# A change to a kernel

A Trainium2 kernel in raw Bass. Each change is traced through the code before it is run; then its result is given, and at the end why.

## The inputs

From the reference program:

~~~python
kernel_name = 'mk_flamingo_gated_d1_seqx_r4_1dc17b'
~~~

The reference program's inputs, by name, type and shape:

~~~text
x: float32 [4, 1024, 256]
ctx_1024: float32 [4, 77, 256]
g_xattn: float32 [1]
g_ffn: float32 [1]
L0_xattn_Wq: float32 [256, 256]
L0_xattn_bq: float32 [256]
L0_xattn_Wk: float32 [256, 256]
L0_xattn_bk: float32 [256]
L0_xattn_Wv: float32 [256, 256]
L0_xattn_bv: float32 [256]
L0_xattn_Wo: float32 [256, 256]
L0_xattn_bo: float32 [256]
L0_ffn_w_router: float32 [256, 8]
L0_ffn_w1: float32 [8, 256, 1024]
L0_ffn_b1: float32 [8, 1024]
L0_ffn_w2: float32 [8, 1024, 256]
L0_ffn_b2: float32 [8, 256]
~~~

## The kernel

This version passes the check below. Parts that the changes do not touch are left out, as marked.

~~~python
import math
from contextlib import ExitStack
import concourse.bass as bass
from concourse import mybir
F32 = mybir.dt.float32
F16 = mybir.dt.float16
BF16 = mybir.dt.bfloat16
I32 = mybir.dt.int32
U32 = mybir.dt.uint32
ALU = mybir.AluOpType
ACT = mybir.ActivationFunctionType
AX = mybir.AxisListType
P = 128
BATCH, SEQ, D = 4, 1024, 256
KEYS = 77
HEADS = 16
DH = D // HEADS
E = 8
HID = 1024
TOKENS = BATCH * SEQ
LN_EPS = 1e-5
KC = D // P
HC = HID // P
PAIR = 2 * P
PAIRS = TOKENS // PAIR
# ... lines 26 to 31 left out
PCH = -(-SCORES // P)
# ... lines 33 to 35 left out
ROWS_HELD = 3
SHIFTS = KEYS + 2 * P
# ... lines 38 to 43 left out
SLOTS = 256
SB = SLOTS // P
FULL_TILES = TOKENS * 2 // SLOTS - (E - 1)
SMALL_TILES = (TOKENS * 2 - FULL_TILES * SLOTS) // P + E - 1
MAX_TILES = FULL_TILES + SMALL_TILES
# ... lines 49 to 54 stand in the diff
RUNS = 2 * E
REGION = TOKENS + SLOTS
ROUTED = E * REGION + SLOTS
ROW = D + E + 1
W_SCALE = 64.0
LENDING = slice(E - 3, E)
def chunk_heads(c):
    first = P * c // KEYS
# ... lines 63 to 70 left out
def ready(eng, sem, item, per=1, part=None):
    value = item * per + (per if part is None else part)
    if isinstance(value, int) and value <= 0:
        return
    eng.wait_ge(sem, value)
def settled(eng, sem, item, per=1, part=None):
# ... lines 77 to 86 left out
def pipeline(even, odd, first=-2):
# ... lines 88 to 90 left out
def setup_phase(nc, t, k):
    banks = k.banks
    with ExitStack() as ctx:
        def sb(name, shape, dt=F32):
            return ctx.enter_context(nc.sbuf_tensor(name, shape, dt))
        def sem(name):
            return ctx.enter_context(nc.semaphore(name))
# ... lines 98 to 112 left out
        xn_t = (k.xn_t, k.xn_t_1)
# ... lines 114 to 118 left out
        made = sem("made")
# ... lines 120 to 130 left out
        with nc.Block() as block:
# ... lines 132 to 201 left out
            def _(pool):
# ... lines 203 to 206 left out
                pool.affine_select(out=k.ident[:], in_=k.ident[:], compare_op=ALU.not_equal, fill=1.0, base=0,
                                   pattern=[[-1, P]], channel_multiplier=1).then_inc(made, 1)
                pool.affine_select(out=k.before[:], in_=k.ones[:], compare_op=ALU.is_gt, fill=0.0, base=0,
                                   pattern=[[1, P]], channel_multiplier=-1).then_inc(made, 1)
                pool.affine_select(out=head_mask[:], in_=head_mask[:], compare_op=ALU.is_ge, fill=0.0, base=0,
                                   pattern=[[-DH, P // DH]], channel_multiplier=1).then_inc(made, 1)
# ... lines 213 to 216 left out
                pool.wait_ge(made, 6)
                pool.affine_select(out=head_mask[:], in_=head_mask[:], compare_op=ALU.is_ge, fill=0.0, base=DH - 1,
                                   pattern=[[DH, P // DH]], channel_multiplier=-1).then_inc(made, 1)
                pool.iota(iota_i[:], pattern=[[1, E]], base=0, channel_multiplier=0).then_inc(made, 1)
                pool.iota(iota_j[:], pattern=[[1, LATE_TILES]], base=0, channel_multiplier=0).then_inc(made, 1)
                pool.iota(k.token_no[:], pattern=[[P, TOKENS // P]], base=0, channel_multiplier=1).then_inc(made, 1)
# ... lines 223 to 233 stand in the diff
                pool.memset(k.prob[:, :, SCORES:PCH * P], 0.0).then_inc(made, 1)
                pool.memset(k.shift, 0.0).then_inc(k.shift_made, 1)
                pool.wait_ge(k.shift_made, 1)
                pool.affine_select(out=k.shift, in_=k.shift, compare_op=ALU.not_equal, fill=1.0, base=P,
                                   pattern=[[-1, SHIFTS]], channel_multiplier=1).then_inc(k.shift_made, 1)
                def factors(j):
                    pool.wait_ge(k.stats1, 4 * (j + 1))
                    pool.tensor_scalar(k.var_eps[:, j], k.mv[:, j, :, 1:2], LN_EPS, None, ALU.add).then_inc(k.factors1, 1)
                    pool.tensor_scalar(k.neg_mean[:, j], k.mv[:, j, :, 0:1], -1.0, None, ALU.mult).then_inc(k.factors1, 1)
# ... lines 243 to 248 left out
                pool.affine_select(out=k.spread_top[0:HEADS], in_=k.spread_top[0:HEADS], compare_op=ALU.is_ge, fill=0.0,
                                   base=0, pattern=[[1, PCH * P]], channel_multiplier=-KEYS).then_inc(top_made, 1)
# ... lines 251 to 258 left out
                pool.affine_select(out=k.spread_top[0:HEADS], in_=k.spread_top[0:HEADS], compare_op=ALU.is_ge, fill=0.0,
                                   base=KEYS - 1, pattern=[[-1, PCH * P]], channel_multiplier=KEYS).then_inc(top_made, 1)
# ... lines 261 to 404 left out
def main_phase(nc, t, k, out, routed):
    S, T, V = k.banks[:, 0:4], k.banks[:, 4:7], k.banks[:, 7]
    PROJ, TURN, NORM, ROUTE = (S[:, i] for i in range(4))
    MAX_T = T[:, 2, PAIR:PAIR + P // 2].bitcast(BF16)
    n_bias = E * HC
    NT = LATE_TILES
# ... lines 411 to 417 stand in the diff
        def sb(name, shape, dt=F32):
            return ctx.enter_context(nc.sbuf_tensor(name, shape, dt))
        def sem(name):
            return ctx.enter_context(nc.semaphore(name))
        x_in, prob, row, pos, scat, x_in_ld = k.x_in, k.prob, k.row, k.pos, k.scat, k.x_in_ld
        q_hi, q_lo, x_norm, xn_t = k.q_hi, k.q_lo, k.x_norm, k.xn_t
# ... lines 424 to 431 stand in the diff
        den = sb("den", [P, 2, HEADS])
        offset = sb("offset", [P, 2, 1])
# ... lines 434 to 446 stand in the diff
        tiles_i = sb("tiles_i", [P, 2, E], I32)
        run_length = sb("run_length", [P, 2, E])
# ... lines 449 to 470 left out
        h_hi_flat = prob[:].rearrange("p i n -> p (i n)").bitcast(F16)
        h_lo_flat = k.v_area[:].bitcast(F16)
# ... lines 473 to 479 stand in the diff
        place = sb("place", [P, 2, E])
        placed = sb("placed", [P, 2, 2, E])
        x_res_ld = [sem(f"x_res_ld{i}") for i in range(2)]
        x2_st = [sem(f"x2_st{i}") for i in range(2)]
        v_hi_sb, v_lo_sb, chunk_ps, chunk_act, chunk_dve = (
            sem(n) for n in ("v_hi_sb", "v_lo_sb", "chunk_ps", "chunk_act", "chunk_dve"))
        stats1, factors1, norm1, xt_ps, xt_sb, q_ps, q_sb, q_lo_sb = (
            k.stats1, k.factors1, k.norm1, k.xt_ps, k.xt_sb, k.q_ps, k.q_sb, k.q_lo_sb)
        score_ps, top_ps, x2t_ps, pt_ps, av_ps, logit_ps, ot_ps, wo_ps, rank_ps = (
            sem(n) for n in ("score_ps", "top_ps", "x2t_ps", "pt_ps", "av_ps", "logit_ps", "ot_ps", "wo_ps", "rank_ps"))
        top_t_sb, x2t_sb, pt_sb, prob_abs, ot_sb, router_exp, w_hi, norm2 = (
            sem(n) for n in ("top_t_sb", "x2t_sb", "pt_sb", "prob_abs", "ot_sb", "router_exp", "w_hi", "norm2"))
# ... lines 492 to 498 stand in the diff
        EARLY_OPS = 15
        b2_ld = sem("b2_ld")
        row_ld, meta_ld, meta_in = k.row_ld, k.meta_ld, k.meta_in
        row_hi, row_lo = sem("row_hi"), sem("row_lo")
        added = [sem(f"added{i}") for i in range(2)]
        small_ld, small_meta_ld = ([[sem(f"{n}{i}{b}") for b in range(2)] for i in range(2)]
                                   for n in ("small_ld", "small_meta_ld"))
        small_added = [sem(f"small_added{i}") for i in range(2)]
        hid_ps, hid_sb, h_hi_sb, h_lo_sb = (sem(n) for n in ("hid_ps", "hid_sb", "h_hi_sb", "h_lo_sb"))
        y_ps, y_bias, y_sb, meta_sb = (sem(n) for n in ("y_ps", "y_bias", "y_sb", "meta_sb"))
        def expert(eng, tile):
            if isinstance(tile, int) and tile < EARLY_TILES:
                eng.wait_ge(early_plan, EARLY_OPS)
            if isinstance(tile, int) and tile == EARLY_TILES:
                eng.wait_ge(plan, PLAN_OPS)
            return eng.value_load(k.expert_of[0:1, bass.ds(tile, 1)], min_val=0, max_val=E - 1)
# ... lines 515 to 519 left out
        late_meta = top[:].rearrange("p i n -> p (i n)")[:, 0:2 * SB * (E + 1)].rearrange(
            "p (j b n) -> p j b n", j=2, b=SB)
        def meta_of(j, pj):
            if isinstance(j, int) and j in OWN_META:
                return meta[:, j] if j < 4 else late_meta[:, j - 4]
            return meta[:, pj]
# ... lines 526 to 531 stand in the diff
        def chunk_parts(turn):
            bank, chunks = CHUNK_BANKS[turn]
# ... lines 534 to 542 left out
        def layer_halves(j, half):
            hi, lo = ((k.w1_hi, k.w1_lo), (k.w2_hi, k.w2_lo))[j % 2]
# ... lines 545 to 547 left out
        with nc.Block() as block:
            @block.sync
            def _(sp):
# ... lines 551 to 570 left out
                def load_small(t):
                    before = t - 2 if t < FULL_TILES + 2 else t - 4
                    p, h, b = small_turn(t)
                    if t == FULL_TILES:
                        sp.wait_ge(k.pads, 16 * (E + 1))
# ... lines 576 to 580 left out
                    sp.dma_start(meta_in[:, p, b], routed[bass.ds(at, P), D:ROW]).then_inc(small_meta_ld[p][b], 16)
                def step(m, par):
                    j, mj, pj = item(m, par, 2)
                    if tile_exists(j):
                        load_tile(j, pj)
# ... lines 586 to 595 stand in the diff
                for i in range(ROWS_HELD):
                    sp.wait_ge(scat[i], 64 * len(range(i, EARLY_PAIRS, ROWS_HELD)))
                load_rows(sp, k, routed, 0, 0)
                even(PAIRS)
                odd(PAIRS)
# ... lines 601 to 608 stand in the diff
                even(PAIRS + 2)
# ... lines 610 to 613 left out
                for i in range(ROWS_HELD):
                    sp.wait_ge(scat[i], 64 * len(range(i, PAIRS, ROWS_HELD)))
                sp.wait_ge(plan, PLAN_OPS)
                tile_pipeline(sp, step, EARLY_TILES - 2)
                for i in range(2):
                    sp.wait_ge(added[i], 16 * SB * len(range(i, FULL_TILES, 2)))
                    sp.wait_ge(small_added[i], 16 * len(range(FULL_TILES + 1 - i, MAX_TILES, 2)))
            @block.gpsimd
            def _(pool):
# ... lines 623 to 634 left out
                def even(j):
# ... lines 636 to 643 left out
                    if follows(j + 2):
                        norm_factors(0, stats1, factors1, norm1, j + 2)
                        ready(pool, xt_ps, j + 1)
                        for tile in range(2):
                            pool.tensor_scalar(x_norm[:, tile], x_in[:, j % 2, tile], neg_mean[:, 0, tile, 0:1],
                                               rstd[:, 0, tile, 0:1], ALU.add, ALU.mult).then_inc(norm1, 1)
                def odd(j):
                    if exists(j - 4):
                        scatter_rows(j - 4)
# ... lines 653 to 663 stand in the diff
                    ready(pool, row_sb, j, 3, 1)
                    pool.tensor_tensor(row[:, held, :, D:D + E], weighed[:, :, 0], weighed[:, :, 1], ALU.add)\
                        .then_inc(row_sb, 1)
                    ready(pool, row_sb, j, 3)
                    ready(pool, row_hi, j)
                    ready(pool, row_lo, j)
                    settled(pool, places, j, PLACE_OPS, 4)
                    for tile in range(2):
                        for choice in range(2):
                            pool.indirect_dma_start(
                                routed[:, :], bass.IndirectOffsetOnAxis(ap=pos[:, held, tile, choice:choice + 1], axis=0),
                                row[:, held, tile], None).then_inc(scat[held], 16)
# ... lines 676 to 723 left out
                scatter_rows(PAIRS - 2)
# ... lines 725 to 730 stand in the diff
                copy_meta(5, 2, 1)
                tile_pipeline(pool, step, 3)
            @block.scalar
            def _(act):
# ... lines 735 to 739 left out
                def high_values():
                    for half in range(2):
                        act.wait_ge(k.v_done, half + 1)
                        to, values = value_halves(half, k.v_hi)
                        act.activation(to, values, ACT.Copy).then_inc(v_hi_sb, 1)
# ... lines 745 to 756 left out
                def exponentials(i):
                    ready(act, av_ps, i - 1)
                    for g, (first, n) in enumerate(CHUNK_GROUPS):
                        ready(act, pt_ps, i, 3, g + 1)
                        act.activation(prob_t[:, first:first + n, :].rearrange("p c n -> p (c n)"), T[:, g, 0:n * P],
                                       ACT.Exp, scale=DH ** -0.5).then_inc(pt_sb, 1)
                def copy_normalised(j):
                    ready(act, xt_ps, j)
                    ready(act, q_ps, j - 1)
                    act.activation(xn_t[:].rearrange("p c n -> p (c n)"), NORM, ACT.Copy).then_inc(xt_sb, 1)
                def high_half(j, half):
                    hi, lo, staged = layer_halves(j, half)
                    ready(act, stage_ld[half], j, 16)
# ... lines 770 to 786 stand in the diff
                    for c in range(KC):
                        act.activation(attn_t[:, c], TURN[:, c * PAIR:(c + 1) * PAIR], ACT.Identity,
                                       bias=k.bias_t[:, n_bias + 2 * KC + c:n_bias + 2 * KC + c + 1])\
# ... lines 790 to 797 stand in the diff
                    for c in range(q * PER, (q + 1) * PER):
                        ins = act.activation(hid[:, c], H[:, q, c % PER * SLOTS:(c % PER + 1) * SLOTS],
                                             ACT.Gelu_apprx_tanh, bias=k.bias_t[:, bass.ds(e * HC + c, 1)],
                                             scale=1.0 / W_SCALE)
                    ins.then_inc(hid_sb, 1)
# ... lines 803 to 810 left out
                experts = {}
# ... lines 812 to 866 left out
                last = TILES - 1
# ... lines 868 to 894 stand in the diff
                top_halves = top[:].rearrange("p i n -> p (i n)").bitcast(BF16).rearrange(
# ... lines 896 to 898 left out
                def top_scores(i):
                    ready(dve, prob_abs, i)
                    ready(dve, top_ps, i - 2)
                    dve.tensor_reduce(top_part(i, 0), prob[:, i % 2, 0:SCORES].rearrange("p (h k) -> p h k", k=KEYS),
                                      AX.X, ALU.max).then_inc(top_sb, 1)
                def split_top(i, a):
                    ready(dve, top_sb, i, 3, a)
                    dve.tensor_tensor(top_part(i, a), top_part(i, a - 1), top_halves[:, i % 2, a - 1, :, 1],
                                      ALU.subtract).then_inc(top_sb, 1)
# ... lines 908 to 926 left out
                def low_half(j, half):
                    hi, lo, staged = layer_halves(j, half)
                    ready(dve, w_hi, j, 2, half + 1)
                    dve.scalar_tensor_tensor(lo, staged, W_SCALE, hi, ALU.mult, ALU.subtract).then_inc(w_lo, 1)
                def route(j, part, wait=None):
                    if part == 1:
# ... lines 933 to 947 stand in the diff
                            dve.max_index(best_i[:, tile], best[:, tile], logits[:, tile]).then_inc(router, 1)
# ... lines 949 to 967 stand in the diff
                    ready(dve, res_bo, j)
                    dve.scalar_tensor_tensor(x.rearrange("p t d -> p (t d)"), PROJ, k.gates[:, 0:1],
                                             x.rearrange("p t d -> p (t d)"), ALU.mult, ALU.add)\
                        .then_inc(x2_sb, 1)
                def row_statistics(j):
                    ready(dve, x2_sb, j)
                    for tile in range(2):
                        statistics(1, stats2, x_res[:, j % 2], j, tile)
# ... lines 976 to 987 stand in the diff
                        dve.tensor_reduce(pos[:, j % ROWS_HELD], placed[:], AX.X, ALU.add).then_inc(places, 1)
                    dve.tensor_tensor(k.seen[:], k.seen[:], chosen[:, 1], ALU.add).then_inc(places, 1)
                def choose(j):
                    route(j, 2, 1)
                    route(j, 4, 3)
                    route(j, 5)
                    route(j, 7, 6)
                    route(j, 8, 7)
# ... lines 996 to 1003 stand in the diff
                    dve.tensor_copy(count_i[:, 0], ROUTE[:, 2 * E:3 * E]).then_inc(early_plan, 1)
                def plan_early():
                    dve.wait_ge(xt_ps, PAIRS)
                    dve.tensor_tensor(upto, k.tile_no[:, 0:RUNS].unsqueeze(2).to_broadcast([P, RUNS, RUNS]),
                                      k.tile_no[:, 0:RUNS].unsqueeze(1).to_broadcast([P, RUNS, RUNS]), ALU.is_ge)\
# ... lines 1009 to 1014 left out
                    dve.tensor_tensor(early_upto, upto[:, 0:E, 0:E], early_full[:].unsqueeze(1).to_broadcast([P, E, E]),
                                      ALU.mult).then_inc(early_plan, 1)
# ... lines 1017 to 1038 left out
                    dve.scalar_tensor_tensor(k.row_of[:, 0:EARLY_TILES], k.tile_no[:, 0:EARLY_TILES], float(SLOTS),
                                             early_skipped[:, 0:EARLY_TILES], ALU.mult, ALU.add).then_inc(early_plan, 1)
                def split_hidden(j, pj, q):
                    part = slice(q * PER, (q + 1) * PER)
                    ready(dve, hid_sb, j, HID_BANKS, q + 1)
                    ready(dve, y_ps, j - 2)
                    dve.tensor_copy(h_hi[:, pj, part], hid[:, part]).then_inc(h_hi_sb, 1)
                    ready(dve, h_hi_sb, j, HID_BANKS, q + 1)
                    dve.tensor_tensor(h_lo[:, pj, part], hid[:, part], h_hi[:, pj, part], ALU.subtract)\
                        .then_inc(h_lo_sb, 1)
# ... lines 1049 to 1055 stand in the diff
                    if isinstance(j, int) and j == 0:
                        dve.wait_ge(b2_ld, 16)
                    ready(dve, added[pj], mj - 1, 16 * SB)
                    ready(dve, meta_sb, j)
                    for b in range(SB):
                        dve.scalar_tensor_tensor(y[:, pj, b], Y[pj][:, b * D:(b + 1) * D], 1.0 / W_SCALE,
                                                 b2_b[:, bass.ds(e, 1), :].rearrange("p a d -> p (a d)"),
                                                 ALU.mult, ALU.add).then_inc(y_bias, 1)
                        ready(dve, y_bias, j, SB, b + 1)
                        dve.tensor_scalar(y[:, pj, b], y[:, pj, b],
                                          meta_of(j, pj)[:, b, bass.ds(e, 1)], k.gates[:, 1:2],
                                          ALU.mult, ALU.mult).then_inc(y_sb, 1)
                def split_small_hidden(t, q):
                    part, hi, lo = (small_part(h, q) for h in (hid_flat, small_h_hi[t % 2], small_h_lo[t % 2]))
# ... lines 1070 to 1092 left out
                experts = {}
# ... lines 1094 to 1124 left out
                def even(j):
# ... lines 1126 to 1145 left out
                    if follows(j + 1):
                        low_queries(j + 1, PROJ)
                    if token_tile(i - 2):
                        inverse_sums(i - 2)
                    if routed_pair:
                        route(j - 4, 10)
# ... lines 1152 to 1159 stand in the diff
                        plan_early()
                    if follows(j + 3):
                        ready(dve, x_in_ld[(j + 3) % 2], (j + 3) // 2, 16)
                        for tile in range(2):
                            statistics(0, stats1, x_in[:, (j + 3) % 2], j + 3, tile)
# ... lines 1165 to 1180 left out
                    if exists(j - 3):
                        route(j - 3, 1)
                    if exists(j - 2):
                        row_statistics(j - 2)
                low_values()
                pipeline(even, odd)
# ... lines 1187 to 1224 stand in the diff
                dve.scalar_tensor_tensor(run_base[:, 0:E], early[:], float(SLOTS), k.region_of[:], ALU.mult, ALU.add)\
                    .then_inc(plan_consts, 1)
# ... lines 1227 to 1232 left out
                dve.memset(run_base[:, RUNS:RUNS + 1], float(E * REGION)).then_inc(plan_consts, 1)
# ... lines 1234 to 1313 left out
            def _(pe):
# ... lines 1315 to 1345 left out
                def place_values(turn):
                    bank, chunks = CHUNK_BANKS[turn]
                    at = 0
                    for c in chunks:
                        first, heads = chunk_heads(c)
# ... lines 1351 to 1382 left out
                def values(i):
# ... lines 1384 to 1387 left out
                    for g, (start, size) in enumerate(CHUNK_GROUPS):
                        ready(pe, pt_sb, i, 3, g + 1)
                        for c in range(start, start + size):
                            first, n = chunk_heads(c)
# ... lines 1392 to 1394 left out
                def turn_pair(dst, src, done):
                    for c in range(KC):
                        for tile in range(2):
                            mm = pe.transpose(dst[:, c * PAIR + tile * P:c * PAIR + (tile + 1) * P],
                                              src[:, tile, c * P:(c + 1) * P], k.ident[:])
                    mm.then_inc(done, 1)
# ... lines 1401 to 1408 left out
                def project_attention(j):
                    ready(pe, ot_sb, j, KC)
                    ready(pe, x2_sb, j - 1)
                    for tile in range(2):
                        for c in range(KC):
                            mm = pe.matmul(PROJ[:, tile * D:(tile + 1) * D], attn_t[:, c, tile * P:(tile + 1) * P],
                                           k.wo_t[:, c], start=(c == 0), stop=(c == KC - 1))
                    mm.then_inc(wo_ps, 1)
# ... lines 1417 to 1423 stand in the diff
                    for tile in range(2):
                        for c in range(KC):
                            mm = pe.matmul(ROUTE[:, tile * E:(tile + 1) * E], x2_t[:, c, tile * P:(tile + 1) * P],
                                           k.w_router[:, c], start=(c == 0), stop=(c == KC - 1))
                    mm.then_inc(logit_ps, 1)
# ... lines 1429 to 1439 left out
                def first_layer(j, mj, pj, e, q):
                    if isinstance(j, int) and j == 0:
                        if q < HID_BANKS - 1:
                            ready(pe, pt_sb, TILES - 1, 3, q + 1)
                        else:
                            ready(pe, attn_sb, TILES - 1)
                    if q == 0:
                        ready(pe, row_ld[pj], mj, 16)
                    ready(pe, hid_sb, j - 1, HID_BANKS, q + 1)
                    x_hi, x_lo = x_halves[pj]
                    for c in range(q * PER, (q + 1) * PER):
                        n = 0
                        for i in range(KC):
                            for w, x in ((k.w1_hi, x_hi), (k.w1_hi, x_lo), (k.w1_lo, x_hi)):
                                mm = pe.matmul(
                                    H[:, q, c % PER * SLOTS:(c % PER + 1) * SLOTS],
                                    w[:, bass.ds(e, 1), i, c * P:(c + 1) * P].rearrange("p a n -> p (a n)"),
                                    x[:, i], start=(n == 0), stop=(n == 3 * KC - 1))
                                n += 1
                    mm.then_inc(hid_ps, 1)
                def second_layer(j, e, pj, b):
                    last = isinstance(j, int) and j == FULL_TILES - 1
                    if not last:
                        ready(pe, h_lo_sb, j, HID_BANKS)
                    ready(pe, y_bias, j - 2, SB)
                    n = 0
                    for c in range(HC):
                        if last and b == 0 and c % PER == 0:
                            ready(pe, h_lo_sb, j, HID_BANKS, c // PER + 1)
                        for h, w in ((h_hi, k.w2_hi), (h_hi, k.w2_lo), (h_lo, k.w2_hi)):
                            mm = pe.matmul(Y[pj][:, b * D:(b + 1) * D], h[:, pj, c, b * P:(b + 1) * P],
                                           w[:, bass.ds(e, 1), c, :].rearrange("p a n -> p (a n)"),
                                           start=(n == 0), stop=(n == 3 * HC - 1))
                            n += 1
                    if b == SB - 1:
                        mm.then_inc(y_ps, 1)
                def first_small(t, e, c):
# ... lines 1477 to 1482 left out
                    hi, lo = small_rows[p][b][:, 0:KC], small_rows[p][b][:, KC:2 * KC]
# ... lines 1484 to 1492 left out
                def second_small(t, e, c):
# ... lines 1494 to 1496 left out
                    if c % PER == 0:
                        ready(pe, h_lo_sb, t, HID_BANKS, c // PER + 1)
                    for n, (h, width) in enumerate(((small_h_hi, 2 * D), (small_h_lo, D))):
                        mm = pe.matmul(Y[p][:, 0:width], h[p][:, c * P:(c + 1) * P],
                                       k.w2[:, bass.ds(e, 1), c].rearrange("p a i n -> p (a i n)")[:, 0:width],
# ... lines 1502 to 1508 stand in the diff
                        e = expert(pe, j)
                        for q in range(HID_BANKS):
                            first_layer(j, mj, pj, e, q)
# ... lines 1512 to 1559 left out
                def odd(j):
# ... lines 1561 to 1575 left out
                    ready(pe, prob_abs, min(i, TILES - 1))
                    if exists(j - 3):
# ... lines 1578 to 1583 stand in the diff
                        turn_normalised(j + 2)
                    if token_tile(i - 1):
# ... lines 1586 to 1592 stand in the diff
                turn_top(last)
                ranks(PAIRS - 4)
                turn_probs(last)
# ... lines 1596 to 1625 stand in the diff
def load_rows(sp, k, routed, tile, par):
    at = sp.value_load(k.row_of[0:1, bass.ds(tile, 1)], min_val=0, max_val=E * REGION)
    sp.dma_start_transpose(k.x_t[:, par].rearrange("p (c n) -> p c n", n=SLOTS),
                           routed.bitcast(F16)[bass.ds(at, SLOTS), 0:2 * D]).then_inc(k.row_ld[par], 16)
    sp.dma_start(k.meta_in[:, par], routed[bass.ds(at, SLOTS), D:ROW].rearrange("(t p) r -> p t r", p=P))\
        .then_inc(k.meta_ld[par], 16)
def gated_cross_attention_and_experts(nc, t, out):
    k = Kept()
    with ExitStack() as ctx:
        def sb(name, shape, dt=F32):
            return ctx.enter_context(nc.sbuf_tensor(name, shape, dt))
# ... lines 1637 to 1642 left out
        k.before = sb("before", [P, P], BF16)
        k.bias_t = sb("bias_t", [P, E * HC + 3 * KC])
        k.gates = sb("gates", [P, 2])
        k.expert_no = sb("expert_no", [P, E])
# ... lines 1647 to 1653 stand in the diff
        k.expert_of = sb("expert_of", [P, MAX_TILES], I32)
        k.row_of = sb("row_of", [P, MAX_TILES], I32)
        k.x_t = sb("x_t", [P, 2, 2 * KC * SLOTS], F16)
        k.meta_in = sb("meta_in", [P, 2, SB, E + 1])
        k.row_ld, k.meta_ld = ([ctx.enter_context(nc.semaphore(f"{n}{i}")) for i in range(2)] for n in ("row_ld", "meta_ld"))
        k.pads = ctx.enter_context(nc.semaphore("pads"))
        k.scat = [ctx.enter_context(nc.semaphore(f"scat{i}")) for i in range(ROWS_HELD)]
        k.x_in_ld = [ctx.enter_context(nc.semaphore(f"x_in_ld{i}")) for i in range(2)]
        k.stage_ld = [ctx.enter_context(nc.semaphore(f"stage_ld{i}")) for i in range(2)]
        k.v_done, k.v_ones, k.top_copied, k.shift_made = (
            ctx.enter_context(nc.semaphore(n)) for n in ("v_done", "v_ones", "top_copied", "shift_made"))
        k.stage = sb("stage", [P, 2, HALF_LAYER])
        routed = nc.dram_tensor("routed", [ROUTED, ROW], F32, kind="Internal").ap()
        with ExitStack() as attn_ctx:
            def sba(name, shape, dt=F32):
                return attn_ctx.enter_context(nc.sbuf_tensor(name, shape, dt))
# ... lines 1670 to 1707 left out
            k.stats1, k.factors1, k.norm1, k.xt_ps, k.xt_sb, k.q_ps, k.q_sb, k.q_lo_sb = (
                attn_ctx.enter_context(nc.semaphore(n))
# ... lines 1710 to 1730 left out
~~~

## The check

Each version is built for the chip and then run in the instruction-level simulator with its race detector on. The run must end, and the outputs must be finite and agree with the reference within bounds. A version can fail by a data race, a semaphore race, a deadlock, NaN or inf, wrong values, a read of memory that it has not written, or a refusal by the build. The simulator fills memory that was never written with NaN and refuses most reads of bytes that still belong to an earlier tile.

## Change 1, to the kernel above

~~~diff
--- before.py
+++ after.py
@@ -49,6 +49,7 @@
 EARLY_TILES = 6
 OWN_META = (2, 3, 4, 5)
 EARLY_PAIRS = 10
+LAST_PAIRS = PAIRS - 3
 LATE_FULL = FULL_TILES - EARLY_TILES
 LATE_TILES = MAX_TILES - EARLY_TILES
 assert EARLY_PAIRS * 4 * 128 > (EARLY_TILES - 1) * SLOTS + E * (SLOTS - 1)
@@ -223,11 +224,7 @@
                 pool.memset(k.minus_half[:], -0.5).then_inc(made, 1)
                 pool.memset(k.euler[:], math.e).then_inc(euler_made, 1)
                 pool.memset(k.seen[:], 0.0).then_inc(made, 1)
-                pool.memset(k.pad_rows[:], 0.0).then_inc(made, 1)
-                pool.wait_ge(made, 13)
-                pool.iota(k.pad_rows[:, :, ROW - 1:ROW].bitcast(I32), pattern=[[P, SB], [1, 1]], base=TOKENS,
-                          channel_multiplier=1).then_inc(made, 1)
-                pool.wait_ge(made, 14)
+                pool.wait_ge(made, 12)
                 pool.tensor_copy(k.ident_bf[:], k.ident[:]).then_inc(made, 1)
                 pool.memset(k.top[:], 0.0).then_inc(made, 1)
                 pool.memset(k.top_t[:], 0.0).then_inc(made, 1)
@@ -411,7 +408,7 @@
     HID_BANKS = 4
     PER = HC // HID_BANKS
     H = k.banks[:, 4:8]
-    Y = [PROJ, TURN]
+    Y = [NORM, PROJ]
     x_rows = t["x"].rearrange("b s d -> (b s) d").rearrange("(j t p) d -> j p t d", t=2, p=P)
     out_rows = out[0:TOKENS, :].rearrange("(j t p) d -> j p t d", t=2, p=P)
     with ExitStack() as ctx:
@@ -424,8 +421,9 @@
         stats, mv, var_eps, rstd, neg_mean = k.stats, k.mv, k.var_eps, k.rstd, k.neg_mean
         top, top_t = k.top, k.top_t
         x_res = sb("x_res", [P, 2, 2, D])
-        attn_t = sb("attn_t", [P, KC, PAIR])
-        x2_t = sb("x2_t", [P, KC, PAIR])
+        turned = sb("turned", [P, 2, KC, PAIR])
+        attn_t, x2_t = turned[:, 0], turned[:, 1]
+        pad_rows = turned[:].rearrange("p a c n -> p (a c n)")[:, 0:SB * ROW].rearrange("p (b r) -> p b r", b=SB)
         prob_t = sb("prob_t", [P, PCH, P])
         attn = sb("attn", [P, 2, D])
         stage, stage_ld = k.stage, k.stage_ld
@@ -434,13 +432,13 @@
         logits = sb("logits", [P, 2, E])
         best = sb("best", [P, 2, E])
         best_i = sb("best_i", [P, 2, E], U32)
-        l_shift = sb("l_shift", [P, 2, E])
+        l_shift = sb("l_shift", [P, 2, 2, E])
         l_exp = sb("l_exp", [P, 2, E])
         l_sum = sb("l_sum", [P, 2])
         l_rec = sb("l_rec", [P, 2])
         share = sb("share", [P, 2, 2])
         best_f = sb("best_f", [P, 2, 2])
-        mask = sb("mask", [P, 2, 2, E])
+        mask = sb("mask", [P, 2, 2, 2, E])
         weighed = sb("weighed", [P, 2, 2, E])
         chosen = sb("chosen", [P, 2, E], BF16)
         count_i = sb("count_i", [P, 2, E], I32)
@@ -473,7 +471,7 @@
         h_hi, h_lo = (h[:, 0:2 * HC * SLOTS].rearrange("p (i c n) -> p i c n", i=2, c=HC) for h in (h_hi_flat, h_lo_flat))
         small_h_hi, small_h_lo = (
             [h[:, i * HC * SLOTS:i * HC * SLOTS + HC * P] for i in range(2)] for h in (h_hi_flat, h_lo_flat))
-        normed = x2_t[:].rearrange("p c n -> p (c n)").rearrange("p (t d) -> p t d", t=2)
+        x2_rows, last_rows = (x.rearrange("p c n -> p (c n)").rearrange("p (t d) -> p t d", t=2) for x in (x2_t, xn_t[:]))
         y = prob_t[:].rearrange("p c n -> p (c n)")[:, 0:2 * SB * D].rearrange("p (i b d) -> p i b d", i=2, b=SB)
         b2_b = k.arena[:, 0:E * D].rearrange("p (e d) -> p e d", e=E)
         meta = sb("meta", [P, 4, SB, E + 1])
@@ -492,7 +490,9 @@
         top_sb, den_sb, attn_sb, x2_sb, stats2, router, places = (
             sem(n) for n in ("top_sb", "den_sb", "attn_sb", "x2_sb", "stats2", "router", "places"))
         factors2, res_bo, row_sb, w_lo = (sem(n) for n in ("factors2", "res_bo", "row_sb", "w_lo"))
-        ROUTER_OPS = 12
+        ROUTER_OPS = 9
+        SHARE_OPS = 3
+        shared, pad_made = sem("shared"), sem("pad_made")
         PLACE_OPS = 5
         count_ps, plan_consts, plan, early_plan = (sem(n) for n in ("count_ps", "plan_consts", "plan", "early_plan"))
         PLAN_OPS = 31
@@ -526,6 +526,10 @@
         def small_meta(tile):
             p, _, b = small_turn(tile)
             return meta[:, p + 2 * (1 - b), 0]
+        def normed(j):
+            if j < LAST_PAIRS:
+                return x2_rows
+            return last_rows if j == LAST_PAIRS else x_in[:, j % 2]
         def row_halves(j):
             halves = row[:, j % ROWS_HELD, :, 0:D].bitcast(F16)
             return halves[:, :, 0:D], halves[:, :, D:2 * D]
@@ -586,10 +590,13 @@
                     if small_exists(j):
                         load_small(j)
                     if isinstance(j, int) and j == EARLY_TILES:
+                        sp.wait_ge(pad_made, 2)
+                        sp.dma_start(routed[E * REGION:ROUTED, :].rearrange("(t p) r -> p t r", p=P),
+                                     pad_rows).then_inc(k.pads, 16)
                         for e in range(E):
                             at = sp.value_load(k.pad_at[0:1, e:e + 1], min_val=0, max_val=E * REGION - SLOTS)
                             sp.dma_start(routed[bass.ds(at, SLOTS), :].rearrange("(t p) r -> p t r", p=P),
-                                         k.pad_rows[:]).then_inc(k.pads, 16)
+                                         pad_rows).then_inc(k.pads, 16)
                 pipeline(even, odd)
                 sp.wait_ge(early_plan, EARLY_OPS)
                 sp.wait_ge(q_ps, PAIRS)
@@ -601,8 +608,6 @@
                 sp.wait_ge(score_ps, 4 * TILES)
                 sp.dma_start(b2_b.rearrange("p e d -> p (e d)"),
                              t["L0_ffn_b2"].rearrange("e d -> (e d)").partition_broadcast(P)).then_inc(b2_ld, 16)
-                sp.dma_start(routed[E * REGION:ROUTED, :].rearrange("(t p) r -> p t r", p=P),
-                             k.pad_rows[:]).then_inc(k.pads, 16)
                 even(PAIRS + 1)
                 sp.wait_ge(wo_ps, PAIRS)
                 load_rows(sp, k, routed, 1, 1)
@@ -653,11 +658,11 @@
                 def route_power(j):
                     ready(pool, router, j, ROUTER_OPS, 4)
                     pool.tensor_tensor(l_exp[:].rearrange("p t e -> p (t e)"), k.euler[:].to_broadcast([P, 2 * E]),
-                                       l_shift[:].rearrange("p t e -> p (t e)"), ALU.pow).then_inc(router_exp, 1)
+                                       l_shift[:, j % 2].rearrange("p t e -> p (t e)"), ALU.pow).then_inc(router_exp, 1)
                 def scatter_rows(j):
                     held = j % ROWS_HELD
-                    ready(pool, router, j, ROUTER_OPS)
-                    pool.tensor_tensor(weighed[:], mask[:], share[:].unsqueeze(3).to_broadcast([P, 2, 2, E]),
+                    ready(pool, shared, j, SHARE_OPS)
+                    pool.tensor_tensor(weighed[:], mask[:, j % 2], share[:].unsqueeze(3).to_broadcast([P, 2, 2, E]),
                                        ALU.mult).then_inc(row_sb, 1)
                     pool.tensor_copy(row[:, held, :, ROW - 1:ROW].bitcast(I32),
                                      k.token_no[:, 2 * j:2 * j + 2].unsqueeze(2)).then_inc(row_sb, 1)
@@ -725,6 +730,11 @@
                 copy_meta(2, 1, 0)
                 route_power(PAIRS - 1)
                 scatter_rows(PAIRS - 1)
+                ready(pool, logit_ps, PAIRS - 1)
+                pool.memset(pad_rows, 0.0).then_inc(pad_made, 1)
+                pool.wait_ge(pad_made, 1)
+                pool.iota(pad_rows[:, :, ROW - 1:ROW].bitcast(I32), pattern=[[P, SB], [1, 1]], base=TOKENS,
+                          channel_multiplier=1).then_inc(pad_made, 1)
                 copy_meta(3, 1, 1)
                 copy_meta(4, 2, 0)
                 step(1, 0)
@@ -770,17 +780,22 @@
                     act.activation(hi, staged, ACT.Copy, scale=W_SCALE).then_inc(w_hi, 1)
                 def normalise_row(j):
                     ready(act, factors2, j, FACTOR_OPS[1])
-                    ready(act, logit_ps, j - 1)
+                    if j < LAST_PAIRS:
+                        ready(act, logit_ps, j - 1)
+                    elif j == LAST_PAIRS:
+                        ready(act, q_ps, PAIRS - 1)
+                    else:
+                        ready(act, norm1, PAIRS - 1, 2)
                     for tile in range(2):
-                        act.activation(normed[:, tile], x_res[:, j % 2, tile], ACT.Identity,
+                        act.activation(normed(j)[:, tile], x_res[:, j % 2, tile], ACT.Identity,
                                        scale=rstd[:, 1, tile, 0:1], bias=offset[:, tile, 0:1]).then_inc(norm2, 1)
                 def high_row(j):
                     ready(act, norm2, j, 2)
                     ready(act, scat[j % ROWS_HELD], j // ROWS_HELD - 1, 64)
-                    act.activation(row_halves(j)[0], normed, ACT.Copy).then_inc(row_hi, 1)
+                    act.activation(row_halves(j)[0], normed(j), ACT.Copy).then_inc(row_hi, 1)
                 def route_exp(j):
                     ready(act, router, j, ROUTER_OPS, 4)
-                    act.activation(l_exp[:], l_shift[:], ACT.Exp).then_inc(router_exp, 1)
+                    act.activation(l_exp[:], l_shift[:, j % 2], ACT.Exp).then_inc(router_exp, 1)
                 def copy_attention(j):
                     ready(act, ot_ps, j)
                     ready(act, wo_ps, j - 1)
@@ -790,8 +805,8 @@
                             .then_inc(ot_sb, 1)
                 def copy_rows(j):
                     ready(act, x2t_ps, j)
-                    ready(act, row_lo, j)
-                    act.activation(x2_t[:].rearrange("p c n -> p (c n)"), TURN, ACT.Copy).then_inc(x2t_sb, 1)
+                    ready(act, row_lo, min(j, LAST_PAIRS - 1))
+                    act.activation(x2_t.rearrange("p c n -> p (c n)"), TURN, ACT.Copy).then_inc(x2t_sb, 1)
                 def gelu(j, e, q):
                     ready(act, hid_ps, j, HID_BANKS, q + 1)
                     ready(act, h_lo_sb, j - 1, HID_BANKS, q + 1)
@@ -868,27 +883,28 @@
                 copy_attention(PAIRS - 2)
                 normalise_row(PAIRS - 3)
                 copy_top(last)
-                high_row(PAIRS - 3)
                 route_exp(PAIRS - 4)
                 exponentials(last)
                 copy_rows(PAIRS - 3)
+                high_row(PAIRS - 3)
+                first, second = expert(act, 0), expert(act, 1)
+                normalise_row(PAIRS - 2)
                 copy_attention(PAIRS - 1)
                 route_exp(PAIRS - 3)
-                e = expert(act, 0)
                 act.wait_ge(w_lo, 2 * PAIRS)
-                gelu(0, e, 0)
-                normalise_row(PAIRS - 2)
+                gelu(0, first, 0)
+                gelu(0, first, 1)
+                gelu(0, first, 2)
+                copy_rows(PAIRS - 2)
+                gelu(0, first, 3)
                 high_row(PAIRS - 2)
-                gelu(0, e, 1)
-                copy_rows(PAIRS - 2)
-                gelu(0, e, 2)
                 normalise_row(PAIRS - 1)
+                gelu(1, second, 0)
+                copy_rows(PAIRS - 1)
+                gelu(1, second, 1)
                 high_row(PAIRS - 1)
-                gelu(0, e, 3)
-                copy_rows(PAIRS - 1)
-                e = expert(act, 1)
-                for q in range(HID_BANKS):
-                    gelu(1, e, q)
+                gelu(1, second, 2)
+                gelu(1, second, 3)
                 tile_pipeline(act, step, 2)
             @block.vector
             def _(dve):
@@ -933,15 +949,17 @@
                         ready(dve, logit_ps, j)
                     if part == 10:
                         ready(dve, router_exp, j)
-                    if wait:
+                    if wait and part < 10:
                         (settled if part in (2, 5) else ready)(dve, router, j, ROUTER_OPS, wait)
+                    elif wait:
+                        ready(dve, shared, j, SHARE_OPS, wait)
                     if part == 1:
                         dve.tensor_copy(logits[:].rearrange("p t e -> p (t e)"), ROUTE[:, 0:2 * E]).then_inc(router, 1)
                     if part == 2:
                         for tile in range(2):
                             dve.max(best[:, tile], logits[:, tile]).then_inc(router, 1)
                     if part == 4:
-                        dve.tensor_tensor(l_shift[:], best[:], best[:, :, 0:1].to_broadcast([P, 2, E]), ALU.subtract)\
+                        dve.tensor_tensor(l_shift[:, j % 2], best[:], best[:, :, 0:1].to_broadcast([P, 2, E]), ALU.subtract)\
                             .then_inc(router, 1)
                     if part == 5:
                         for tile in range(2):
@@ -949,19 +967,19 @@
                     if part == 7:
                         dve.tensor_copy(best_f[:], best_i[:, :, 0:2]).then_inc(router, 1)
                     if part == 8:
-                        ready(dve, row_sb, j - 1, 3)
-                        dve.tensor_tensor(mask[:], k.expert_no[:].unsqueeze(1).unsqueeze(1).to_broadcast([P, 2, 2, E]),
+                        ready(dve, row_sb, j - 2, 3)
+                        dve.tensor_tensor(mask[:, j % 2], k.expert_no[:].unsqueeze(1).unsqueeze(1).to_broadcast([P, 2, 2, E]),
                                           best_f[:].unsqueeze(3).to_broadcast([P, 2, 2, E]), ALU.is_equal)\
                             .then_inc(router, 1)
                     if part == 9:
-                        dve.tensor_tensor(chosen[:], mask[:, :, 0], mask[:, :, 1], ALU.add).then_inc(router, 1)
+                        dve.tensor_tensor(chosen[:], mask[:, j % 2, :, 0], mask[:, j % 2, :, 1], ALU.add).then_inc(router, 1)
                     if part == 10:
-                        dve.tensor_reduce(l_sum[:], l_exp[:], AX.X, ALU.add).then_inc(router, 1)
+                        dve.tensor_reduce(l_sum[:], l_exp[:], AX.X, ALU.add).then_inc(shared, 1)
                     if part == 11:
-                        dve.reciprocal(l_rec[:], l_sum[:]).then_inc(router, 1)
+                        dve.reciprocal(l_rec[:], l_sum[:]).then_inc(shared, 1)
                     if part == 12:
                         dve.tensor_tensor(share[:], l_exp[:, :, 0:2], l_rec[:].unsqueeze(2).to_broadcast([P, 2, 2]),
-                                          ALU.mult).then_inc(router, 1)
+                                          ALU.mult).then_inc(shared, 1)
                 def add_attention(j):
                     x = x_res[:, j % 2]
                     ready(dve, wo_ps, j)
@@ -976,12 +994,13 @@
                     aggregate(1, stats2, factors2, j)
                 def place_rows(j):
                     ready(dve, rank_ps, j)
+                    ready(dve, scat[j % ROWS_HELD], j // ROWS_HELD - 1, 64)
                     dve.tensor_tensor(place[:], ROUTE[:, 0:2 * E].rearrange("p (t e) -> p t e", e=E),
                                       k.region_of[:].unsqueeze(1).to_broadcast([P, 2, E]), ALU.add)\
                         .then_inc(places, 1)
                     dve.tensor_tensor(k.seen[:], k.seen[:], chosen[:, 0], ALU.add).then_inc(places, 1)
                     ready(dve, places, j, PLACE_OPS, 1)
-                    dve.tensor_tensor(placed[:], mask[:], place[:].unsqueeze(2).to_broadcast([P, 2, 2, E]),
+                    dve.tensor_tensor(placed[:], mask[:, j % 2], place[:].unsqueeze(2).to_broadcast([P, 2, 2, E]),
                                       ALU.mult).then_inc(places, 1)
                     ready(dve, places, j, PLACE_OPS, 3)
                     with nc.allow_low_precision(reason="whole numbers below 2**24"):
@@ -996,8 +1015,8 @@
                     route(j, 9, 8)
                 def shares(j):
                     route(j, 10)
-                    route(j, 11, 10)
-                    route(j, 12, 11)
+                    route(j, 11, 1)
+                    route(j, 12, 2)
                 def planned(part):
                     dve.wait_ge(early_plan, part)
                 def count_early():
@@ -1049,7 +1068,7 @@
                 def low_row(j):
                     ready(dve, row_hi, j)
                     hi, lo = row_halves(j)
-                    dve.tensor_tensor(lo, normed, hi, ALU.subtract).then_inc(row_lo, 1)
+                    dve.tensor_tensor(lo, normed(j), hi, ALU.subtract).then_inc(row_lo, 1)
                 def finish_rows(j, mj, pj):
                     e = expert(dve, j)
                     ready(dve, y_ps, j)
@@ -1152,8 +1171,8 @@
                     if token_tile(i - 2):
                         normalise_attn(i - 2)
                     if routed_pair:
-                        route(j - 4, 11, 10)
-                        route(j - 4, 12, 11)
+                        route(j - 4, 11, 1)
+                        route(j - 4, 12, 2)
                 def odd(j):
                     i = 2 * j + 1
                     if j - 4 == EARLY_PAIRS:
@@ -1187,38 +1206,38 @@
                 even(PAIRS)
                 add_attention(PAIRS - 2)
                 row_statistics(PAIRS - 2)
-                low_row(PAIRS - 3)
                 inverse_sums(TILES - 1)
                 normalise_attn(TILES - 1)
                 route(PAIRS - 3, 1)
                 choose(PAIRS - 3)
                 add_attention(PAIRS - 1)
                 row_statistics(PAIRS - 1)
-                place_rows(PAIRS - 3)
-                shares(PAIRS - 3)
                 dve.wait_ge(pt_ps, 3 * TILES)
                 dve.wait_ge(av_ps, TILES)
                 split_hidden(0, 0, 0)
-                low_row(PAIRS - 2)
+                split_hidden(0, 0, 1)
+                place_rows(PAIRS - 3)
+                shares(PAIRS - 3)
+                low_row(PAIRS - 3)
                 route(PAIRS - 2, 1)
                 choose(PAIRS - 2)
+                split_hidden(0, 0, 2)
+                split_hidden(0, 0, 3)
                 place_rows(PAIRS - 2)
-                for q in range(1, HID_BANKS):
-                    split_hidden(0, 0, q)
-                shares(PAIRS - 2)
-                low_row(PAIRS - 1)
+                low_row(PAIRS - 2)
                 route(PAIRS - 1, 1)
                 choose(PAIRS - 1)
                 split_hidden(1, 1, 0)
                 place_rows(PAIRS - 1)
-                for q in range(1, HID_BANKS):
-                    split_hidden(1, 1, q)
+                split_hidden(1, 1, 1)
+                shares(PAIRS - 2)
+                low_row(PAIRS - 1)
+                split_hidden(1, 1, 2)
+                split_hidden(1, 1, 3)
+                finish_rows(0, 0, 0)
+                for q in range(HID_BANKS):
+                    split_hidden(2, 0, q)
                 shares(PAIRS - 1)
-                finish_rows(0, 0, 0)
-                split_hidden(2, 0, 0)
-                split_hidden(2, 0, 1)
-                split_hidden(2, 0, 2)
-                split_hidden(2, 0, 3)
                 def done(part):
                     dve.wait_ge(plan, part)
                 dve.wait_ge(norm1, 2 * PAIRS)
@@ -1417,7 +1436,7 @@
                 def turn_rows(j):
                     ready(pe, norm2, j, 2)
                     ready(pe, ot_sb, min(j + 1, PAIRS - 1), KC)
-                    turn_pair(TURN, normed, x2t_ps)
+                    turn_pair(TURN, normed(j), x2t_ps)
                 def router_logits(j):
                     ready(pe, x2t_sb, j)
                     ready(pe, places, j - 1, PLACE_OPS, 1)
@@ -1502,7 +1521,7 @@
                                        start=(c == 0 and n == 0), stop=(c == HC - 1 and n == 1), skip_group_check=True)
                     if c == HC - 1:
                         mm.then_inc(y_ps, 1)
-                experts = {}
+                experts, early_experts = {}, []
                 def step(m, par):
                     j, mj, pj = item(m, par, 0)
                     if tile_exists(j):
@@ -1578,6 +1597,8 @@
                         turn_rows(j - 3)
                     if exists(j - 2):
                         project_attention(j - 2)
+                    if j == PAIRS - 1:
+                        early_experts.extend(expert(pe, tile) for tile in range(2))
                     if exists(j - 3):
                         router_logits(j - 3)
                     if exists(j + 2):
@@ -1586,7 +1607,7 @@
                         turn_probs(i - 1)
                 pipeline(even, odd, 0)
                 last = TILES - 1
-                first, second = expert(pe, 0), expert(pe, 1)
+                first, second = early_experts
                 score_banks_free(TILES)
                 turn_attention(PAIRS - 2)
                 values(last - 1)
@@ -1596,30 +1617,30 @@
                 turn_rows(PAIRS - 3)
                 project_attention(PAIRS - 2)
                 values(last)
+                first_layer(0, 0, 0, first, 0)
                 router_logits(PAIRS - 3)
                 turn_attention(PAIRS - 1)
-                first_layer(0, 0, 0, first, 0)
+                first_layer(0, 0, 0, first, 1)
                 project_attention(PAIRS - 1)
+                first_layer(0, 0, 0, first, 2)
                 ranks(PAIRS - 3)
-                first_layer(0, 0, 0, first, 1)
                 turn_rows(PAIRS - 2)
-                first_layer(0, 0, 0, first, 2)
+                first_layer(0, 0, 0, first, 3)
                 router_logits(PAIRS - 2)
-                first_layer(0, 0, 0, first, 3)
+                first_layer(1, 0, 1, second, 0)
+                first_layer(1, 0, 1, second, 1)
                 ranks(PAIRS - 2)
                 turn_rows(PAIRS - 1)
-                first_layer(1, 0, 1, second, 0)
-                first_layer(1, 0, 1, second, 1)
-                router_logits(PAIRS - 1)
                 first_layer(1, 0, 1, second, 2)
                 first_layer(1, 0, 1, second, 3)
+                router_logits(PAIRS - 1)
+                pe.wait_ge(xt_sb, PAIRS)
+                second_layer(0, first, 0, 0)
                 ranks(PAIRS - 1)
-                pe.wait_ge(x2_sb, PAIRS)
-                second_layer(0, first, 0, 0)
+                second_layer(0, first, 0, 1)
                 pe.wait_ge(places, PLACE_OPS * PAIRS)
                 pe.matmul(ROUTE[:, 0:E], k.ones[:], k.seen[:], start=True, stop=True).then_inc(count_ps, 1)
-                second_layer(0, first, 0, 1)
-                pe.wait_ge(x2t_sb, PAIRS)
+                pe.wait_ge(x2_sb, PAIRS)
                 tile_pipeline(pe, step, 2)
 class Kept:
     pass
@@ -1647,7 +1668,6 @@
         k.tile_no = sb("tile_no", [P, LATE_TILES])
         k.region_of = sb("region_of", [P, E])
         k.seen = sb("seen", [P, E], BF16)
-        k.pad_rows = sb("pad_rows", [P, SB, ROW])
         k.row = sb("row", [P, ROWS_HELD, 2, ROW])
         k.pos = sb("pos", [P, ROWS_HELD, 2, 2], U32)
         k.pad_at = sb("pad_at", [P, E], I32)
~~~

### Trace

1. The hunks, in order.
- `LAST_PAIRS = PAIRS - 3`; TOKENS 4096 and PAIR 256 give PAIRS 16, so it is 13.
- Setup: `k.pad_rows` memset and iota leave; `made` loses two increments.
- `Y` moves from [PROJ, TURN] to [NORM, PROJ] (banks 2, 0).
- `turned` [P,2,KC,PAIR] holds `attn_t`, `x2_t` and an overlaid `pad_rows`.
- `l_shift` and `mask` get two slots.
- `normed` becomes a function: x2_t, xn_t or x_in.
- `router` has 9 counts per pair; `shared` takes 3; `pad_made` is new.
- Sync: all nine pad DMAs are issued at tile 6.
- Pool: scatter waits on `shared`; the pad fill follows `scatter_rows(15)`.
- ScalarE: new waits and tail order.
- VectorE: route parts split, scat wait in `place_rows`, new tail.
- PE: early expert loads, new tail, waits moved.
- The `pad_rows` allocation leaves.

2. `made`. Six increments precede `pool.wait_ge(made, 6)`. Then come head_mask 7, the iotas 8, 9, 10, minus_half 11 and seen 12 (`euler` uses another semaphore). So `wait_ge(made, 12)` is exact. ident_bf is 13, top 14, top_t 15, prob 16, where the old total was 18. A hidden wait for 17 or 18 would hang, but none is printed. Open only in left-out lines.

3. Pad overlay. ROW = 265, so 2*265 = 530 words cover all 512 of attn_t and 18 of x2_t, inside 1024. Does the memset overtake a reader? It waits for `logit_ps` of pair 15. `router_logits(15)` follows `project_attention(15)` on PE, and the Trainium skill (tensor engine page) says matmuls complete in program order. The last x2_t write, `copy_rows(15)`, feeds that matmul. VectorE's last x2_rows read is low_row(12), before `copy_rows(13)` through `row_lo`. The iota follows `pad_made` 1 and the DMAs wait for 2. Closed. Pads total 16*9, matching `16 * (E + 1)` before the first small tile at 25.

4. Borrowed `normed` buffers. Pair 13 writes xn_t after `q_ps` 16, the last query projection. Pairs 14 and 15 write x_in[0] and x_in[1] after `norm1` 32, the last Pool read. Each is 512 words in the [P,2,D] form. No later pair reuses these, so high_row, low_row and turn_rows keep intact data.

5. x2_t without `logit_ps, j - 1` for j >= 13. Can `copy_rows(13)` overwrite what router_logits(12) reads? It waits for `x2t_ps` 14, from turn_rows(13), issued after router_logits(12). For 14 and 15 the turn also follows the previous logits. PE order closes this. The `row_lo` bound min(j, 12) suits the last x2_rows user. TURN is read by copy_rows(13) before turn_attention(15), because router_logits(13) waits for x2t_sb; turn_rows(15) likewise follows router_logits(14).

6. Two-slot mask and l_shift. Part 8 of pair j waits for row_sb of j-2, whose third count follows the Pool read of mask. l_shift[1] for pair 15 is written after shares(13), which waited for router_exp 14. l_shift[0] for 14 follows shares(12). Both closed.

7. l_exp is still single, and `router` no longer counts the shares. Could exp(15) overwrite before shares(14) reads? VectorE does choose(15) before shares(14), so `router` alone allows it. But `route_power(PAIRS - 1)` stands after `scatter_rows(PAIRS - 2)` on Pool, which waits for shared 45, the end of shares(14). For 14, choose(14) is issued after shares(13), and for 13 after even(16), which holds shares(12). Closed.

8. `share` is single too. shares(15) needs router_exp 16, from Pool after scatter(14). Earlier pairs rest on router_exp, which comes after normalise_row's wait on factors2. Pool's factors2 lines are left out, so their place relative to scatter cannot be checked.

9. Row and pos slots. Scatter writes column ROW-1 of row[held] before waiting for row_hi, and low_row(13) now follows shares(13). Can pair 10's DMA still be reading? `place_rows(13)` waits scat[1] for item 3, value 4*64-64+0 = 192 by the formula at least.

10. Correction to that value: item is 13//3-1 = 3, so ready gives 3*64+64 = 256. Pairs 1, 4, 7, 10 give 4*64 = 256. It covers pair 10. place_rows precedes shares for 13, 14 and 15, so scatter starts behind it. This closes pos and row together.

11. PSUM. second_layer(0) writes NORM after `score_banks_free(TILES)` and `xt_sb` 16. Tile 1 writes PROJ after `x2_sb` 16. TURN is no longer a Y bank, so dropping the x2t_sb wait leaves nothing there. H[0] for tile 0 waits for pt_sb of group 0, and H[3] for attn_sb. ROUTE: logits(14) waits for places of 13, and logits(15) for those of 14.

12. Tail deadlock, run by hand. PE reaches first_layer(0,0), logits(13), attention 15, first(0,1). ScalarE does normalise 14, copy_attention(15), exp(13), gelu(0,0), (0,1), (0,2). VectorE splits 0 and 1, places 13, shares 13, low 13. PE turns 14 from norm2. copy_rows(14) needs only gelu(0,2) before it, so logits(14) completes. choose(14), splits 2 and 3, and place 14 follow ranks(14). high_row(14) follows gelu(0,3). Pair 15: gelu(1,0) needs h_lo(0,0), already done; copy_rows(15), logits(15), choose(15) with row_sb of 13 follow. second_layer(0,b0) has all h_lo of tile 0, then ranks(15). shares(14) needs Pool's power for 14, whose line is left out.

13. shares(15) now follows split_hidden(2). Does tile 2 need pair 15 scattered? Pool's `copy_meta(2, 1, 0)` precedes scatter_rows(15), so tile 2 is loaded before the all-pairs scat wait, as far as its meta copy shows. finish_rows(0) needs second_layer(0,b1), available without shares(15). Sync's wait on pad_made sits at tile 6, after those scat waits. No cycle found.

14. Early expert loads at PE odd(15) wait for early_plan 15. VectorE's plan_early is in odd(14) and needs xt_ps 16, issued by PE odd(13) through turn_normalised(15). No cycle. Weights for first_layer(0,0): norm2 of 13 depends on row_statistics(13), at the end of VectorE's odd(15); the low_half call sites are hidden, but the w1 set ends at layer 14.

15. `split_hidden(0,0,1)` is earlier, still behind pt_ps and av_ps, which free prob and v_area. chosen for 14 and 15 is rewritten only after place_rows of the preceding pair.

16. Weighed: no printed line gives a fault. The riskiest access is the Pool write of l_exp and row columns once `router` stopped covering the shares. It is closed by `ready(pool, shared, j, SHARE_OPS)` before route_power(15), and by the scat wait in place_rows. Residual risk lies in Pool's hidden tail order and hidden `made` waits. The forecast is a pass.

Verdict before the run: it passes the check (chance of passing: 77 in 100).

### Result

The version failed with a data race.

~~~text
RaceCondition: Single-core race (core 0)
WRITE(share) without proper synchronization with prior op READ(share) which is Pool instruction #270, but this WRITE is only synchronized with Pool instructions through #269.
Prior Instruction I-2225 :  PL TensorTensor wait:S[shared]>=39 out=[dt.float32@weighed_set:[[32, 128], [1, 32]]] in=[dt.float32@mask_set:[[64, 128], [1, 32]], dt.float32@share_set:[[4, 128], [1, 4], [0, 8]]] op=AluOpType.mult  update:S[row_sb]++1
Current Instruction I-8178 : DVE TensorTensor wait:S[shared]>=41 out=[dt.float32@share_set:[[4, 128], [1, 4]]] in=[dt.float32@l_exp_set:[[16, 128], [8, 2], [1, 2]], dt.float32@l_rec_set:[[2, 128], [1, 2], [0, 2]]] op=AluOpType.mult  update:S[shared]++1
~~~

## Trying a fix

The READ waits for `shared` 39 = 3*13, so it is `scatter_rows(12)` forming `weighed`. The WRITE waits for 41 = 3*13+2, so it is part 12 of pair 13 refilling the single `share`. VectorE is ordered only through Pool #269, one short of that read, #270. Before the change, part 8 of pair 13 waited for `row_sb` of pair 12 ahead of part 12. The change doubled `mask` and loosened that line to `j - 2`, but `share` kept one slot. Step 8 left this reuse open. Part 12 must wait for pair j-1's `row_sb`, 39 for pair 13. A wait there keeps part 8's new freedom, which restoring `j - 1` would undo. `mask` and `l_shift` have two slots, and step 7 orders `l_exp`, so neither needs an added wait.

~~~diff
--- before.py
+++ after.py
@@ -979,4 +979,5 @@
                         dve.reciprocal(l_rec[:], l_sum[:]).then_inc(shared, 1)
                     if part == 12:
+                        ready(dve, row_sb, j - 1, 3)
                         dve.tensor_tensor(share[:], l_exp[:, :, 0:2], l_rec[:].unsqueeze(2).to_broadcast([P, 2, 2]),
                                           ALU.mult).then_inc(shared, 1)
~~~

All three `row_sb` increments of pair j-1 precede its waits for `row_hi`, `row_lo` and `places`, and the first belongs to the read of `share`. For pair 0 the wait vanishes. At pair 13 the need is `scatter_rows(12)`, whose shares are already complete; for pairs 14 and 15 nearby waits ask as much. The new risk is a cycle through Pool's left-out order, likely absent. A later fault that this race hid weighs more. Chance of passing: 80 in 100.

The patched version passed the check.

The pass confirms that pair 13's refill lacked a wait for pair 12; the patched version was not run on a chip. The patch cures the fault. It gives up the overlap of part 12 with two Pool steps after the read, the token-number copy and the gate sum, since the full count includes them. Two slots for `share`, selected by `j % 2`, were another place to mend.

## Why change 1 failed

The rule comes from the Trainium skill (architecture page): engines run in parallel, and unsynchronized access to the same memory is a real hazard. VectorE may therefore refill a single slot only when some wait, direct or through a chain of other waits, orders the refill after Pool's last read of it. `ready(dve, row_sb, j - 1, 3)` in part 8 protected `share` as a side effect. A chip could weigh pair 12's rows with pair 13's shares.

The trace in hindsight. Step 8 had the right buffer ("`share` is single too"), but tested only `shares(15)` against `scatter_rows(14)`. It then let "Earlier pairs rest on router_exp" stand without trying pair 13. That pair's exponential is ScalarE's `route_exp(PAIRS - 3)`, which waits for `router`, not for Pool's `row_sb`. `normalise_row(PAIRS - 2)` before it waits for `factors2`, whose Pool lines are left out, so step 8 was right that this path could not be checked; the message shows that it does not cover the read. `place_rows(13)` waits for `scat` of pair 10, not of pair 12.

Step 6 judged the relaxed wait of part 8 by the two slots of `mask`, and did not ask what else the removed `j - 1` wait had protected. Comparing the old and new line would have pointed to `share`.

Step 9's first value, 192, was wrong and step 10 rightly corrected it to 256. In step 12, of the work said to follow ranks(14), only `place_rows(14)` waits for `rank_ps`; `choose(14)` and the splits do not. Step 16 ranked `l_exp` and the row columns as riskiest, while the fault lay in `share`. Its "no printed line gives a fault" did not hold: the printed hunk weakens the wait in part 8, though only the message settles that no left-out line orders the refill. The patched version passed with the wait for `row_sb` added at the write of `share`.

To carry over. When a change relaxes a wait, as here from j-1 to j-2 because one tensor got a second slot, list every other buffer that the old wait also protected, and check each for every pair, the tail included.
